# A change to a kernel

A Trainium2 kernel in Tile. Each change is traced through the code before it is run; then its result is given, and at the end why.

## The inputs

From the reference program:

~~~python
kernel_name = 'mk_audio_tower_d1_tok_aud1d512_c5a754'
~~~

The reference program's inputs, by name, type and shape:

~~~text
x: float32 [64, 80000]
L0_attn_Wk: float32 [512, 32]
L0_attn_bk: float32 [32]
L0_attn_Wq: float32 [512, 32]
L0_attn_bq: float32 [32]
L0_attn_Wv: float32 [512, 512]
L0_attn_bv: float32 [512]
L0_attn_set_weights: float32 [4]
L0_attn_pos_freqs: float32 [8]
L0_attn_Wg: float32 [512, 512]
L0_attn_bg: float32 [512]
L0_attn_pos_weight: float32 [1]
L0_attn_Wo: float32 [512, 512]
L0_attn_bo: float32 [512]
L0_ffn_Wg: float32 [512, 16]
L0_ffn_bg: float32 [16]
L0_ffn_We: float32 [16, 512, 512]
L0_ffn_be: float32 [16, 512]
~~~

## The kernel

This version passes the check below.

~~~python
import math
from contextlib import ExitStack
from itertools import chain
import numpy as np
import concourse.bacc as bacc
import concourse.bass as bass
import concourse.tile as tile
from concourse import mybir
from concourse._compat import with_exitstack
from concourse.bass_utils import run_bass_kernel_spmd
from concourse.masks import make_identity
F32 = mybir.dt.float32
I32 = mybir.dt.int32
AF = mybir.ActivationFunctionType
ALU = mybir.AluOpType
AX = mybir.AxisListType
B, L, D = 64, 157, 512
T_IN = 80000
P = 128
C = D // P
H = D // 2
GB = 4
NG = B // GB
LP = 160
Q = P // GB
NM = LP // Q
TAIL = NM - 1
SLOT = [0, 1, 3, 4, 2]
HT = P // 2
HN = HT + 2 * P
LT = L - Q * TAIL
SETS, PLANES = 4, 8
F = SETS * PLANES
E = 16
EPS = 1e-5
PI = math.pi
ROUND = 1.5 * 2.0**23
SEES = [(0, LP), (Q, LP), (2 * Q, LP), (2 * Q, LP), (2 * Q, 3 * Q)]
START = [sum(hi - lo for lo, hi in SEES[:n]) for n in range(NM)]
NS = sum(hi - lo for lo, hi in SEES)
ORDER = [TAIL, *range(TAIL)]
@with_exitstack
def audio_tower(ctx: ExitStack, tc: tile.TileContext, a, out):
    nc = tc.nc
    ctx.enter_context(tc.manual_schedule())
    pool = lambda name, bufs, **kw: ctx.enter_context(tc.tile_pool(name=name, bufs=bufs, **kw))
    const = pool("const", 1)
    p1 = pool("p1", 1)
    p2 = pool("p2", 2)
    small = pool("small", 8)
    ps_mm = pool("ps_mm", 3, space=bass.MemoryType.PSUM)
    ps_tr = pool("ps_tr", 2, space=bass.MemoryType.PSUM)
    def load(name, shape, src=None):
        t = const.tile(shape, F32, name=name, tag=name)
        nc.sync.dma_start(out=t, in_=a[name] if src is None else src)
        return t
    def psum():
        return ps_mm.tile([P, 2, 512], F32, tag="mm", name="mm")
    def bank():
        return ps_tr.tile([P, 512], F32, tag="tr", name="tr")
    S = [{} for _ in range(NG)]
    sub = lambda *x: nc.vector.tensor_tensor(*x, ALU.subtract)
    add = lambda *x: nc.vector.tensor_tensor(*x, ALU.add)
    def half(x, m):
        return x[:, :, HN * m : HN * (m + 1)]
    def tile_of(x, n):
        return x[..., P * SLOT[n] : P * (SLOT[n] + 1)]
    def load_half(g, m):
        if g < NG:
            if m == 0:
                S[g]["xT"] = p1.tile([P, C, 2 * HN], F32, tag="xT", name="xT", bufs=2)
            nc.sync.dma_start(out=half(S[g]["xT"], m), in_=a["frames"][g, m])
    def fold_once(g, m, engine=nc.gpsimd):
        if g < NG:
            ft = half(S[g]["xT"], m)
            even = p2.tile([P, 2, HN], F32, tag="even", name="even")
            add(even, ft[:, :2], ft[:, 2:])
            engine.tensor_tensor(ft[:, :2], ft[:, :2], ft[:, 2:], ALU.subtract)
            S[g]["even", m] = even
    def fold_twice(g, m):
        if g < NG:
            ft, even = half(S[g]["xT"], m), S[g].pop(("even", m))
            add(ft[:, 2], even[:, 0], even[:, 1])
            sub(ft[:, 3], even[:, 0], even[:, 1])
            for n in range(2):
                to, by = ft[:, n], ft[:, 1 - n]
                nc.vector.scalar_tensor_tensor(to, by, lift[:, n : n + 1], to, ALU.mult, ALU.add)
    load_half(0, 0)
    dct_e = load("dct_e", [P, 2, P])
    trig_o = load("trig_o", [P, 2, P + 1])
    lift = load("lift", [P, 2])
    load_half(0, 1)
    def load_raw(name, n):
        t = p1.tile([P, C, n], F32, tag="we", name=name, bufs=GB)
        nc.sync.dma_start(out=t, in_=a[name])
        return t
    raw_v = load_raw("wv", D)
    tables = p1.tile([P, 6, P], F32, tag="we", name="tables", bufs=GB)
    nc.sync.dma_start(out=tables, in_=a["tables"])
    raw_kq = load_raw("wkq", 2 * F)
    bv = load("bv", [P, D], a["bv"].partition_broadcast(P))
    raw_g = load_raw("wg", D)
    freqs = load("freqs", [2 * PLANES, 1])
    ptrig = load("ptrig", [2 * PLANES, 3])
    pos = load("pos", [2 * PLANES, LP])
    posw = load("posw", [P, 1], a["posw"].partition_broadcast(P))
    setw = load("setw", [2 * F, SETS], a["setw"].partition_broadcast(2 * F))
    setsel = load("setsel", [2 * F, SETS])
    hbg = load("hbg", [P, C], a["bg"])
    bkq = load("bkq", [P, 1])
    bo = load("bo", [P, D], a["bo"].partition_broadcast(P))
    hmask = load("hmask", [P, NS])
    load_half(1, 0)
    load_half(1, 1)
    wo = load("wo", [P, C, D])
    rwg = load("rwg", [P, C, Q])
    rbg = load("rbg", [P, GB, E], a["rbg"].partition_broadcast(P))
    revexp = load("revexp", [P, GB, E])
    rowbase = load("rowbase", [P, 3])
    wv = const.tile([P, C, D], F32, name="wv", tag="wv")
    wg = const.tile([P, C, D], F32, name="wg", tag="wg")
    wkq = const.tile([P, C, 2 * F], F32, name="wkq", tag="wkq")
    ident = const.tile([P, P], F32, name="ident", tag="ident")
    make_identity(nc, ident)
    mean = const.tile([P, P], F32, name="mean", tag="mean")
    nc.gpsimd.memset(mean, 1.0 / D)
    power = const.tile([P, 1], F32, name="power", tag="power")
    nc.gpsimd.memset(power, -0.5)
    quarter = const.tile([P, 1], F32, name="quarter", tag="quarter")
    nc.gpsimd.memset(quarter, PI / 2)
    def warm(n):
        ps = bank()
        for _ in range(n):
            nc.tensor.matmul(ps[:, :P], ident, ident, start=True, stop=True)
    def through_dct(raw, to, n, summed=False):
        if summed:
            total = p1.tile([P, 2, n], F32, tag="x2T", name="total")
            nc.gpsimd.tensor_tensor(total, raw[:, :2], raw[:, 2:], ALU.add)
            nc.gpsimd.tensor_tensor(total[:, 0], total[:, 0], total[:, 1], ALU.add)
            yield
        ps = bank()[:, :n]
        if summed:
            nc.tensor.matmul(ps, mean, total[:, 0], start=True, stop=True)
        else:
            for c in range(C):
                nc.tensor.matmul(ps, mean, raw[:, c], start=(c == 0), stop=(c == C - 1))
        sub(raw, raw, ps.unsqueeze(1).to_broadcast([P, C, n]))
        yield
        for k, parts in enumerate((((0, 1), (1, 3)), ((2, 1), (3, 3)), ((4, 0),), ((5, 2),))):
            if k % 2 == 0:
                ps = psum()
            for i, (table, r) in enumerate(parts):
                nc.tensor.matmul(
                    ps[:, k % 2, :n], tables[:, table], raw[:, r], start=(i == 0), stop=(i == len(parts) - 1)
                )
            if k % 2:
                nc.scalar.copy(to[:, k - 1 : k + 1], ps[:, :, :n])
                yield
    def statistics(h):
        st = small.tile([P, 6], F32, tag="st", name="st")
        nc.vector.bn_stats(st, h)
        mv = small.tile([P, 2], F32, tag="mv", name="mv")
        nc.vector.bn_aggr(mv, st)
        rstd = small.tile([P, 1], F32, tag="rstd", name="rstd")
        nc.gpsimd.tensor_scalar(rstd, mv[:, 1:2], EPS, None, ALU.add)
        nc.gpsimd.tensor_tensor(rstd, rstd, power, ALU.pow)
        shift = small.tile([P, 1], F32, tag="shift", name="shift")
        nc.gpsimd.tensor_scalar(shift, mv[:, 0:1], rstd, -1.0, ALU.mult, ALU.mult)
        return rstd, shift
    def by_tokens(ps, x, n, w):
        for c in range(C):
            nc.tensor.matmul(ps, tile_of(x[:, c], n), w[:, c, :], start=(c == 0), stop=(c == C - 1))
        return ps
    def embed(g, n):
        s = S[g]
        if n == 0:
            s["res"] = {}
            s["res2"] = []
        h = psum()
        h, odd = h[:, 0, :], h[:, 1, :].rearrange("p (n j) -> p n j", n=2)
        by_r = h.rearrange("p (j r) -> p r j", r=4)
        ft = tile_of(s["xT"], n)
        for i in range(2):
            nc.tensor.matmul(by_r[:, 2 * i, :], ft[:, 2 + i], dct_e[:, i, :], start=True, stop=True)
        for i in range(2):
            nc.tensor.matmul(odd[:, i, : P + 1], ft[:, i], trig_o[:, i, :], start=True, stop=True)
        s["h", n] = h, odd
    def embed_statistics(g, n):
        s = S[g]
        h, odd = s.pop(("h", n))
        by_r = h.rearrange("p (j r) -> p r j", r=4)
        sines = p2.tile([P, P + 1], F32, tag="sines", name="sines")
        nc.scalar.copy(sines, odd[:, 1, : P + 1])
        add(by_r[:, 1, :], odd[:, 0, :P], sines[:, :P])
        sub(by_r[:, 3, :], odd[:, 0, 1 : P + 1], sines[:, 1 : P + 1])
        rstd, shift = statistics(h)
        rstd1 = small.tile([P, 1], F32, tag="rstd1", name="rstd1")
        nc.gpsimd.tensor_scalar(rstd1, rstd, 1.0, None, ALU.add)
        s["rstd", n] = rstd
        s["st", n] = h, shift, rstd1
    def embed_res(g, n):
        s = S[g]
        h, shift, rstd1 = s.pop(("st", n))
        if n == TAIL:
            r = p1.tile([P, D], F32, tag="res_t", name="res_t", bufs=2)
        else:
            if n % 2 == 0:
                s["res2"].append(p1.tile([P, 2, D], F32, tag="res", name="res", bufs=5))
            r = s["res2"][-1][:, n % 2, :]
        nc.scalar.activation(r, h, AF.Identity, bias=shift, scale=rstd1)
        s["res"][n] = r
    def add_bo(g, n):
        r = S[g]["res"][n]
        nc.gpsimd.tensor_tensor(r, r, bo, ALU.add)
    def spread(g, n):
        s = S[g]
        tr = bank()[:, :P]
        nc.tensor.transpose(tr, s["rstd", n].to_broadcast([P, P]), ident)
        x = tile_of(s["xT"], n)
        nc.vector.tensor_tensor(x, x, tr.unsqueeze(1).to_broadcast([P, C, P]), ALU.mult)
    def quarters(w):
        return [[w[:, 2 * k : 2 * k + 2, n * H : (n + 1) * H] for n in range(2)] for k in range(2)]
    def weight_sums(w, t):
        (b11, b12), (b21, b22) = quarters(w)
        sub(t[0], b12, b11)
        yield
        sub(t[1], b22, t[0])
        yield
        sub(t[3], b21, t[1])
        yield
        sub(t[2], b22, b12)
        yield
    def factors(w, t):
        (b11, b12), (b21, b22) = quarters(w)
        return {1: b11, 2: b21, 3: b22, 4: t[3], 5: t[0], 6: t[1], 7: t[2]}
    def halves(x):
        return [[half(x, m)[:, 2 * k : 2 * k + 2] for k in range(2)] for m in range(2)]
    def alike(first, second):
        n = 2 * P
        yield first[:, :, :n], second[:, :, -n:]
        if first.shape[2] > n:
            yield first[:, :, n:], second[:, :, :-n]
    def token_sums(g, tail=True):
        n = HN if tail else 2 * P
        blocks = S[g]["blocks"]
        (a11, a12), (a21, a22) = [[y[:, :, :n] for y in blocks[0]], [y[:, :, -n:] for y in blocks[1]]]
        S[g]["sums"] = made = [
            p1.tile([P, 2, HN], F32, tag=f"sum{i}", name="sum")[:, :, :n] for i in range(4)
        ]
        for (to, x), (_, y) in zip(alike(made[0], a21), alike(made[0], a22)):
            add(to, x, y)
        yield
        sub(made[1], made[0], a11)
        yield
        for (to, y), (x, _) in zip(alike(made[2], a21), alike(a11, a21)):
            sub(to, x, y)
        yield
        sub(made[3], a12, made[1])
        yield
    def operand(g, i):
        (a11, a12), (a21, a22) = S[g]["blocks"]
        return {1: a11, 2: a12, 4: a22}[i] if i in (1, 2, 4) else S[g]["sums"][{3: 3, 5: 0, 6: 1, 7: 2}[i]]
    PRODUCTS = (1, 2, 6, 7, 5, 3, 4)
    def product(g, i, fac):
        ps = psum()[:, 0, :].rearrange("p (b n) -> p b n", b=2)
        x, w = operand(g, i), fac[i]
        lhs = x[:, :, -2 * P :] if i == 4 else x[:, :, : 2 * P]
        for b in range(2):
            for c in range(2):
                nc.tensor.matmul(
                    ps[:, b, :], lhs[:, c, P * b : P * (b + 1)], w[:, c, :], start=(c == 0), stop=(c == 1)
                )
        return ps
    def gather(i, ps, c):
        (c11, c12), (c21, c22) = c
        if i == 1:
            nc.scalar.copy(c12, ps)
        elif i == 2:
            add(c11, ps, c12)
        elif i == 7:
            for (x, to), (y, _) in zip(alike(ps, c21), alike(c12, c21)):
                add(to, x, y)
        elif i == 5:
            add(c12, ps, c12)
            for (x, to), (_, y) in zip(alike(ps, c22), alike(ps, c21)):
                add(to, x, y)
        elif i == 4:
            add(c21, ps, c21)
        else:
            add(c12, ps, c12)
    def value_buffer(g, n):
        s = S[g]
        if n == TAIL:
            s["v", n] = p1.tile([P, D], F32, tag="v_t", name="v_t")
        else:
            s["v2", n // 2] = v = p1.tile([P, 2, D], F32, tag="v", name="v", bufs=2)
            for b in range(2):
                s["v", n + b] = v[:, b, :]
    def value(g, n):
        s = S[g]
        s["vps", n] = by_tokens(psum()[:, 0, :], s["xT"], n, wv)
    def keep_value(g, n):
        s = S[g]
        if n % 2 == 0:
            value_buffer(g, n)
        ps = s.pop(("vps", n))
        if g == 0:
            nc.vector.scalar_tensor_tensor(s["v", n], ps, s["rstd", n], bv, ALU.mult, ALU.add)
        else:
            add(s["v", n], ps, bv)
    def value_product(g, i):
        S[g]["ps"] = i, product(g, i, fac_v)
    def keep_product(g):
        s = S[g]
        i, ps = s.pop("ps")
        if i == 1:
            value_buffer(g, 0)
            value_buffer(g, 2)
        gather(i, ps, [[s["v2", m][:, :, n : n + H] for n in (0, H)] for m in range(2)])
    def add_bv(g, m):
        v = S[g]["v2", m]
        nc.gpsimd.tensor_tensor(v, v, bv.unsqueeze(1).to_broadcast([P, 2, D]), ALU.add)
    sigp = const.tile([P, 1], F32, name="sigp", tag="sigp")
    sigp2 = const.tile([P, 1], F32, name="sigp2", tag="sigp2")
    wvec = const.tile([2 * F, 1], F32, name="wvec", tag="wvec")
    pf = const.tile([2 * PLANES, NM, Q], F32, name="pf", tag="pf")
    kf = const.tile([P, NM, GB, Q], F32, name="kf", tag="kf")
    qf = const.tile([P, NM, GB, Q], F32, name="qf", tag="qf")
    att = const.tile([P, 2, NS], F32, name="att", tag="att")
    share = const.tile([P, NS], F32, name="share", tag="share")
    def constants():
        nc.vector.tensor_scalar(hbg, hbg, 0.5, None, ALU.mult)
        sw = lambda name, n: small.tile([2 * F, n], F32, tag=name, name=name, bufs=1)
        mx, ex, sm, rs, pk = sw("sw1", 1), sw("sw2", SETS), sw("sw3", 1), sw("sw4", 1), sw("sw5", 1)
        nc.vector.tensor_reduce(mx, setw, AX.X, ALU.max)
        nc.vector.tensor_scalar(ex, setw, mx, None, ALU.subtract)
        nc.scalar.activation(ex, ex, AF.Exp)
        nc.scalar.activation(sigp, posw, AF.Tanh, scale=0.5)
        turns = p2.tile([2 * PLANES, LP], F32, tag="even", name="turns")
        nc.vector.tensor_scalar(turns, pos, freqs, None, ALU.mult)
        for _ in range(2):
            whole = p2.tile([2 * PLANES, LP], F32, tag="be", name="whole")
            nc.vector.tensor_scalar(whole, turns, ROUND, ROUND, ALU.add, ALU.subtract)
            rest = p2.tile([2 * PLANES, LP], F32, tag="even", name="rest")
            nc.vector.tensor_tensor(rest, turns, whole, ALU.subtract)
            turns = rest
        folded = p2.tile([2 * PLANES, LP], F32, tag="be", name="folded")
        nc.vector.scalar_tensor_tensor(folded, turns, ptrig[:, 0:1], turns, ALU.mult, ALU.max)
        nc.scalar.activation(pf, folded.rearrange("p (s t) -> p s t", t=Q), AF.Sin, bias=ptrig[:, 2:3], scale=ptrig[:, 1:2])
        nc.gpsimd.memset(kf[2 * F :], 0.0)
        nc.gpsimd.memset(qf[2 * F :], 0.0)
        yield
        nc.vector.tensor_reduce(sm, ex, AX.X, ALU.add)
        nc.vector.reciprocal(rs, sm)
        nc.vector.tensor_tensor(ex, ex, setsel, ALU.mult)
        nc.vector.tensor_reduce(pk, ex, AX.X, ALU.add)
        nc.vector.tensor_tensor(wvec, pk, rs, ALU.mult)
        nc.vector.tensor_scalar(sigp2, sigp, 1.0, None, ALU.add)
        nc.vector.tensor_scalar(sigp, sigp, 0.5, 0.5, ALU.mult, ALU.add)
        yield
        ps = bank()
        for n in range(NM):
            lo, hi = SEES[n]
            for i in range(GB):
                to = ps[Q * i : Q * (i + 1), START[n] : START[n] + hi - lo]
                nc.tensor.matmul(to, pf[:, SLOT[n]], pf[:, lo // Q : hi // Q], start=True, stop=True)
        nc.vector.scalar_tensor_tensor(share, ps[:, :NS], sigp2, hmask, ALU.mult, ALU.mult)
        yield
        rows = slice(2 * F, 2 * F + 2 * PLANES)
        for i in range(GB):
            nc.gpsimd.tensor_copy(kf[rows, :, i], pf)
            nc.vector.tensor_scalar(qf[rows, :, i], pf, sigp[: 2 * PLANES], -1.0, ALU.mult, ALU.mult)
        yield
    all_v = t_v = const.tile([P, 4, 2, H], F32, name="t_v", tag="t_v")
    t_o = const.tile([P, 4, 2, H], F32, name="t_o", tag="t_o")
    t_g = const.tile([P, 3, 2, H], F32, name="t_g", tag="t_g")
    t_g = [t_g[:, 0], t_g[:, 1], quarters(wg)[0][1], t_g[:, 2]]
    t_v, t_o = ([x[:, i] for i in range(4)] for x in (t_v, t_o))
    fac_v, fac_g, fac_o = factors(wv, t_v), factors(wg, t_g), factors(wo, t_o)
    def by_halves(ps):
        return ps[:, :, :HN]
    def project(g):
        s = S[g]
        ps = psum()[:, 0, :]
        for c in range(C):
            for k in range(2):
                nc.tensor.matmul(
                    ps[2 * F * k : 2 * F * (k + 1), :HN],
                    wkq[:, c, :],
                    half(s["xT"], k)[:, c],
                    start=(c == 0),
                    stop=(c == C - 1),
                )
        s["u"] = u = p1.tile([P, 2, HN], F32, tag="gT", name="u")
        nc.scalar.activation(u[:, 0], ps[:, :HN], AF.Tanh, bias=bkq)
    def fold_phases(g):
        u = S[g]["u"]
        nc.vector.scalar_tensor_tensor(u[:, 1], u[:, 0], -1.0, u[:, 0], ALU.mult, ALU.max)
    def phasors(g):
        u = S[g].pop("u")
        for n, to in ((0, kf), (1, qf)):
            for k in range(2):
                rows = slice(2 * F * k + F * n, 2 * F * k + F * (n + 1))
                to_k = to.rearrange("p s b t -> p (s b t)")[:, HN * k : HN * (k + 1)]
                nc.scalar.activation(to_k[F : 2 * F], u[rows, 0], AF.Sin, scale=PI)
                nc.scalar.activation(to_k[:F], u[rows, 1], AF.Sin, bias=quarter[rows], scale=-PI)
    def weigh():
        nc.vector.tensor_scalar(qf[: 2 * F], qf[: 2 * F], wvec, None, ALU.mult)
    def gate_part(g, o):
        s = S[g]
        if o == 0:
            s["gT"] = p1.tile([P, C, 2 * HN], F32, tag="gT", name="gT")
        ps = psum()
        for k in range(2):
            for c in range(C):
                nc.tensor.matmul(
                    ps[:, k, :HN],
                    wg[:, c, o * P : (o + 1) * P],
                    half(s["xT"], k)[:, c],
                    start=(c == 0),
                    stop=(c == C - 1),
                )
        to = s["gT"][:, o].rearrange("p (m t) -> p m t", m=2)
        nc.scalar.activation(to, by_halves(ps), AF.Tanh, bias=hbg[:, o : o + 1], scale=0.5)
    def gate_product(g, i):
        s = S[g]
        if i == 1:
            s["gT"] = p1.tile([P, C, 2 * HN], F32, tag="gT", name="gT")
        ps, rhs, w = psum(), operand(g, i), fac_g[i]
        for o in range(2):
            for c in range(2):
                nc.tensor.matmul(
                    ps[:, o, :HN], w[:, c, o * P : (o + 1) * P], rhs[:, c], start=(c == 0), stop=(c == 1)
                )
        part = halves(s["gT"])
        gather(i, by_halves(ps), part)
        for k, m, n in ((2, 0, 0), (5, 1, 1), (3, 0, 1), (4, 1, 0)):
            if k == i:
                for o in range(2):
                    to = part[m][n][:, o]
                    c = 2 * n + o
                    nc.scalar.activation(to, to, AF.Tanh, bias=hbg[:, c : c + 1], scale=0.5)
    def scores(g):
        ps = bank()
        for n in range(NM):
            lo, hi = SEES[n]
            for i in range(GB):
                to = ps[Q * i : Q * (i + 1), START[n] : START[n] + hi - lo]
                nc.tensor.matmul(to, kf[:, SLOT[n], i], qf[:, lo // Q : hi // Q, i], start=True, stop=True)
        nc.vector.tensor_tensor(att[:, 0], ps[:, :NS], hmask, ALU.mult)
        nc.vector.tensor_tensor(att[:, 1], att[:, 0], share, ALU.add)
    def read(g, c):
        s = S[g]
        if c % 2 == 0:
            parts = [psum(), psum()]
        else:
            parts = [psum(), bank().unsqueeze(1), bank().unsqueeze(1)]
        banks = [ps[:, b, : 2 * LP] for ps in parts for b in range(ps.shape[1])]
        for n in range(NM):
            for i in range(GB):
                q = slice(Q * i, Q * (i + 1))
                lo, hi = SEES[n]
                to = banks[i].rearrange("p (s t) -> p s t", s=2)[:, :, lo:hi]
                by = att[q, :, START[n] : START[n] + hi - lo]
                nc.tensor.matmul(
                    to, s["v", n][q, c * P : (c + 1) * P], by, start=(n == 0), stop=(n == TAIL)
                )
        i = 0
        for ps in parts:
            of = slice(i, i + ps.shape[1])
            i = of.stop
            r = ps[:, :, : 2 * LP].rearrange("p b (s n t) -> p b s n t", s=2, n=NM)
            th = s["gT"][:, c].rearrange("p (n b t) -> p b n t", n=NM, b=GB)[:, of]
            for n, op in enumerate((ALU.mult, ALU.add)):
                nc.vector.tensor_tensor(th, r[:, :, n], th, op)
    def output_product(g, i):
        s = S[g]
        ps = product(g, i, fac_o)
        (r11, r12), (r21, r22) = ([r[:, :, n : n + H] for n in (0, H)] for r in s["res2"])
        more = lambda to, x: nc.gpsimd.tensor_tensor(to, to, x, ALU.add)
        if i == 1:
            s["u"] = u = p2.tile([P, 2, H], F32, tag="u", name="u")
            nc.scalar.copy(u, ps)
        u = s["u"]
        if i in (1, 2):
            add(r11, ps, r11)
        elif i == 6:
            add(u, ps, u)
            more(r12, u)
        elif i == 5:
            add(r12, ps, r12)
            add(r22, ps, r22)
        elif i == 7:
            add(u, ps, u)
            more(r21, u)
            more(r22, u)
        elif i == 3:
            add(r12, ps, r12)
        else:
            add(r21, ps, r21)
    def output_tail(g):
        s = S[g]
        r = s["res"][TAIL]
        add(r, by_tokens(psum()[:, 0, :], s["gT"], TAIL, wo), r)
    def statistics2(g, n):
        s = S[g]
        s["st2", n] = statistics(s["res"][n])
    def normal2(g, n):
        s = S[g]
        if n == TAIL:
            x = p1.tile([P, D], F32, tag="v_t", name="x2_t")
        else:
            if n % 2 == 0:
                s["x22"] = p1.tile([P, 2, D], F32, tag="v", name="x2", bufs=2)
            x = s["x22"][:, n % 2, :]
        rstd, shift = s.pop(("st2", n))
        nc.scalar.activation(x, s["res"][n], AF.Identity, bias=shift, scale=rstd)
        s["x2", n] = x
    def turn_x2(g, n, copy=nc.scalar.copy):
        s = S[g]
        if n == TAIL:
            if g + 1 < NG:
                s["x2T"] = p1.tile([P, C, GB, LP], F32, tag="x2T", name="x2T")
            else:
                x = p1.tile([P, C, 2 * HN], F32, tag="xT", name="x2T_last", bufs=2)
                s["x2T"] = x.rearrange("p c (b t) -> p c b t", b=GB)
        x, tr = s.pop(("x2", n)), bank()
        for c in range(C):
            nc.tensor.transpose(tr[:, c * P : (c + 1) * P], x[:, c * P : (c + 1) * P], ident)
        copy(s["x2T"][:, :, :, Q * n : Q * (n + 1)], tr.rearrange("p (c b t) -> p c b t", c=C, b=GB))
    def route(g):
        s = S[g]
        s["each"] = ps = bank()
        for c in range(C):
            for b in range(GB):
                nc.tensor.matmul(
                    ps[Q * b : Q * (b + 1), :L], rwg[:, c, :], s["x2T"][:, c, b, :L], start=(c == 0), stop=(c == C - 1)
                )
    def route_sum(g):
        s = S[g]
        s["tot"] = tot = p2.tile([P, 1], F32, tag="tot", name="tot")
        nc.vector.tensor_reduce(tot, s.pop("each")[:, :L], AX.X, ALU.add)
    def route_spread(g):
        s = S[g]
        s["all"] = ps = bank()
        nc.tensor.matmul(ps[:, :P], s.pop("tot").to_broadcast([P, P]), ident, start=True, stop=True)
    t = lambda name, shape, dt=F32: p2.tile(shape, dt, tag=name, name=name)
    wide = [P, GB, E]
    over = lambda x: x.unsqueeze(2).to_broadcast(wide)
    def pick(g):
        s = S[g]
        lg = s.pop("all")[:, :P].rearrange("p (b e) -> p b e", b=GB)[:, :, :E]
        s["logit"] = logit = t("logit", wide)
        nc.vector.scalar_tensor_tensor(logit, lg, 1.0 / L, rbg, ALU.mult, ALU.add)
        s["top"] = top = t("top", [P, GB])
        nc.vector.tensor_reduce(top, logit, AX.X, ALU.max)
        score = t("score", wide)
        nc.vector.tensor_tensor(score, logit, over(top), ALU.is_equal)
        nc.vector.tensor_tensor(score, score, revexp, ALU.mult)
        s["rev"] = rev = t("rev", [P, GB])
        nc.vector.tensor_reduce(rev, score, AX.X, ALU.max)
    def fetch(g, rooms=(), parts=1):
        s = S[g]
        ws = [
            rooms[b] if b < len(rooms) else p1.tile([P, C * D], F32, tag="we", name="we", bufs=GB) for b in range(GB)
        ]
        n = C * D // parts
        of = a["we"].rearrange("r (k n) -> (r k) n", k=parts)
        for k in range(parts):
            rows = t("rows", [P, GB], I32)
            base = rowbase[:, parts + k - 1 : parts + k]
            nc.vector.tensor_scalar(rows, s["rev"], float(-P * parts), base, ALU.mult, ALU.add)
            for b in range(GB):
                nc.gpsimd.indirect_dma_start(
                    out=ws[b][:, n * k : n * (k + 1)],
                    out_offset=None,
                    in_=of,
                    in_offset=bass.IndirectOffsetOnAxis(ap=rows[:, b : b + 1], axis=0),
                )
        s["ws"] = [w.rearrange("p (c o) -> p c o", c=C) for w in ws]
    def pick_gate(g):
        s = S[g]
        logit, top, rev = (s.pop(k) for k in ("logit", "top", "rev"))
        nc.vector.tensor_tensor(logit, logit, over(top), ALU.subtract)
        nc.scalar.activation(logit, logit, AF.Exp)
        expf = t("expf", [P, 1])
        for i in range(GB):
            q = slice(Q * i, Q * (i + 1))
            nc.vector.tensor_scalar(expf[q], rev[q, i : i + 1], -1.0, float(E), ALU.mult, ALU.add)
        s["expi"] = expi = t("expi", [P, 1], I32)
        nc.vector.tensor_copy(expi, expf)
        den = t("den", [P, 1])
        for i in range(GB):
            q = slice(Q * i, Q * (i + 1))
            nc.vector.tensor_reduce(den[q], logit[q, i], AX.X, ALU.add)
        s["gate"] = gate = t("gate", [P, 1])
        nc.vector.reciprocal(gate, den)
    def bias(g):
        s = S[g]
        s["be"] = be = p2.tile([P, D], F32, tag="be", name="be")
        nc.gpsimd.indirect_dma_start(
            out=be,
            out_offset=None,
            in_=a["be"],
            in_offset=bass.IndirectOffsetOnAxis(ap=s["expi"], axis=0),
        )
    def add_bias(g, n):
        s = S[g]
        nc.vector.scalar_tensor_tensor(s["res"][n], s["be"], s["gate"], s["res"][n], ALU.mult, ALU.add)
    def expert_chunk(g, n, c, ps):
        s = S[g]
        for i in range(GB):
            nc.tensor.matmul(
                ps[Q * i : Q * (i + 1), :],
                s["x2T"][:, c, i, Q * n : Q * (n + 1)],
                s["ws"][i][:, c, :],
                start=(c == 0),
                stop=(c == C - 1),
            )
    def expert_out(g, n, ps):
        s = S[g]
        o = s["res"][n]
        nc.vector.scalar_tensor_tensor(o, ps, s["gate"], o, ALU.mult, ALU.add)
        for i in range(GB):
            for lo, hi in ((0, Q),) if n < TAIL else ((0, Q // 2), (Q // 2, LT)):
                queue = nc.sync if g + 1 < NG or i % 2 == 0 else nc.scalar
                queue.dma_start(out=out[GB * g + i, Q * n + lo : Q * n + hi, :], in_=o[Q * i + lo : Q * i + hi, :])
    def expert(g, n, between=lambda c: None):
        ps = bank() if g + 2 < NG else psum()[:, 0, :]
        for c in range(C):
            between(c)
            expert_chunk(g, n, c, ps)
        expert_out(g, n, ps)
    def first_values():
        consts = constants()
        turn_v = through_dct(raw_v, wv, D)
        turn_kq = through_dct(raw_kq, wkq, 2 * F)
        turn_g = through_dct(raw_g, wg, D, summed=True)
        def embedded(n):
            embed_statistics(0, n)
            embed_res(0, n)
        warm(20)
        for m in range(2):
            fold_once(0, m, nc.vector)
            fold_twice(0, m)
        embed(0, 0)
        embed(0, 1)
        embedded(0)
        next(turn_v)
        embed(0, 2)
        embedded(1)
        next(turn_v)
        embedded(2)
        next(turn_v)
        value(0, 0)
        embed(0, 3)
        keep_value(0, 0)
        embedded(3)
        value(0, 1)
        spread(0, 0)
        embed(0, TAIL)
        keep_value(0, 1)
        embedded(TAIL)
        next(turn_g)
        next(turn_kq)
        value(0, 2)
        spread(0, 1)
        next(turn_kq)
        next(turn_kq)
        keep_value(0, 2)
        value(0, 3)
        spread(0, 2)
        next(consts)
        keep_value(0, 3)
        value(0, TAIL)
        spread(0, 3)
        keep_value(0, TAIL)
        spread(0, TAIL)
        fold_once(1, 0)
        next(turn_g)
        project(0)
        fold_phases(0)
        next(turn_g)
        next(consts)
        fold_twice(1, 0)
        fold_once(1, 1)
        phasors(0)
        next(turn_g)
        next(consts)
        next(consts)
        weigh()
        fold_twice(1, 1)
    def first_gate():
        made = chain(weight_sums(wo, t_o), weight_sums(wv, t_v), weight_sums(wg, t_g))
        for n in range(NM):
            embed(1, n)
            embed_statistics(1, n)
            embed_res(1, n)
            add_bo(0, n)
            if n > 0:
                spread(1, n - 1)
            if n < C:
                gate_part(0, n)
                for _ in range(3):
                    next(made)
            if n == 1:
                scores(0)
        spread(1, TAIL)
        load_half(2, 0)
        load_half(2, 1)
    def project_and_values(g):
        turn_x2(g - 1, TAIL)
        project(g)
        turn_x2(g - 1, 2)
        normal2(g - 1, 0)
        normal2(g - 1, 1)
        S[g]["blocks"] = halves(S[g]["xT"])
        made = token_sums(g)
        next(made)
        turn_x2(g - 1, 3)
        fold_phases(g)
        next(made)
        value_product(g, 1)
        turn_x2(g - 1, 0)
        keep_product(g)
        next(made)
        value_product(g, 2)
        turn_x2(g - 1, 1)
        next(made)
        keep_product(g)
        value_product(g, 6)
        phasors(g)
        keep_product(g)
        fold_once(g + 1, 0)
        value_product(g, 7)
        keep_product(g)
        route(g - 1)
        route_sum(g - 1)
        value_product(g, 5)
        keep_product(g)
        route_spread(g - 1)
        pick(g - 1)
        fetch(g - 1)
        value(g, TAIL)
        weigh()
        pick_gate(g - 1)
        keep_value(g, TAIL)
        value_product(g, 3)
        keep_product(g)
        value_product(g, 4)
        fold_twice(g + 1, 0)
        keep_product(g)
    def gate(g):
        bias(g - 1)
        fold_once(g + 1, 1)
        for n, i in enumerate(PRODUCTS):
            gate_product(g, i)
            if n == 1:
                scores(g)
            elif n == 4:
                fold_twice(g + 1, 1)
    def experts_and_embedding(g):
        new = g + 1
        def embedded(n):
            embed_statistics(new, n)
            embed_res(new, n)
        add_bias(g - 1, TAIL)
        expert(g - 1, TAIL)
        embed(new, 0)
        embed(new, 1)
        embedded(0)
        embedded(1)
        add_bv(g, 0)
        add_bias(g - 1, 0)
        load_half(g + 2, 0)
        load_half(g + 2, 1)
        expert(g - 1, 0)
        embed(new, 2)
        spread(new, 0)
        embedded(2)
        spread(new, 1)
        add_bias(g - 1, 1)
        expert(g - 1, 1)
        embed(new, 3)
        embed(new, TAIL)
        spread(new, 2)
        embedded(3)
        embedded(TAIL)
        add_bv(g, 1)
        add_bias(g - 1, 2)
        expert(g - 1, 2)
        spread(new, 3)
        add_bias(g - 1, 3)
        spread(new, TAIL)
        expert(g - 1, 3)
    def attention(g):
        ahead = g + 1 < NG
        if ahead and g > 0:
            for n in range(NM):
                add_bo(g + 1, n)
        for c in range(C):
            read(g, c)
        S[g]["blocks"] = halves(S[g]["gT"])
        made = token_sums(g, tail=False)
        if g == 0:
            for n in range(NM):
                add_bo(1, n)
        for i in (1, 2, 4, 6, 7, 5, 3):
            output_product(g, i)
            if i == 1:
                next(made)
                next(made)
                output_tail(g)
                statistics2(g, TAIL)
            elif i in (2, 4):
                next(made)
                if i == 4:
                    normal2(g, TAIL)
            elif i == 5:
                for n in (2, 3):
                    statistics2(g, n)
        for n in (0, 1):
            statistics2(g, n)
        normal2(g, 2)
        normal2(g, 3)
    for g in range(NG):
        if g == 0:
            first_values()
            first_gate()
        else:
            project_and_values(g)
            gate(g)
            if g + 1 < NG:
                experts_and_embedding(g)
            else:
                add_bv(g, 0)
                add_bv(g, 1)
        attention(g)
    g = NG - 1
    add_bias(g - 1, ORDER[0])
    expert(g - 1, ORDER[0])
    turn_x2(g, TAIL, nc.vector.tensor_copy)
    turn_x2(g, 2)
    normal2(g, 0)
    turn_x2(g, 3, nc.vector.tensor_copy)
    normal2(g, 1)
    def routes(c):
        if c == 1:
            turn_x2(g, 0)
        elif c == 2:
            turn_x2(g, 1, nc.vector.tensor_copy)
        elif c == 3:
            route(g)
            route_sum(g)
    def picks(c):
        if c == 1:
            route_spread(g)
            pick(g)
    add_bias(g - 1, ORDER[1])
    expert(g - 1, ORDER[1], routes)
    add_bias(g - 1, ORDER[2])
    expert(g - 1, ORDER[2], picks)
    spare = p1.tile([P, C, 2 * HN], F32, tag="xT", name="spare", bufs=2)
    flat = [x.rearrange("p c o -> p (c o)") for x in (wv, wg, spare)]
    flat[2] = flat[2][:, : C * D]
    fetch(g, [*flat, all_v.rearrange("p i c o -> p (i c o)")], parts=2)
    pick_gate(g)
    bias(g)
    for n in (3, 4):
        add_bias(g - 1, ORDER[n])
        expert(g - 1, ORDER[n])
    banks = [ps[:, k, :] for ps in [psum() for _ in range(3)] for k in range(2)]
    for c in range(C):
        for n in range(NM):
            if c == 0:
                add_bias(g, n)
            expert_chunk(g, n, c, banks[n])
            if c == C - 1:
                expert_out(g, n, banks[n])
def _constants():
    k = np.arange(D)[:, None].astype(np.float64)
    t = np.arange(D)[None, :].astype(np.float64)
    dct = np.cos(np.pi * (2.0 * t + 1.0) * k / (2.0 * D))
    scale = np.full((D, 1), np.sqrt(2.0 / D))
    scale[0, 0] = np.sqrt(1.0 / D)
    dct = (scale * dct).astype(np.float32)
    ahead = slice(0, P)
    angle = np.pi * (2.0 * np.arange(P)[:, None] + 1.0) / (2.0 * D)
    j = np.arange(P + 1)[None, :]
    cosines = np.sqrt(2.0 / D) * np.cos(angle) * np.where(j < P, np.cos(4 * j * angle), 0.0)
    sines = np.sqrt(2.0 / D) / np.cos(angle) * np.sin(4 * j * angle)
    tables = [cosines[:, :P].T, cosines[:, 1:].T, sines[:, :P].T, -sines[:, 1:].T, dct[0::4, ahead], dct[2::4, ahead]]
    def trig(half, n, turn):
        rows = np.array([[-1.0, -turn, PI / 2]] * half + [[1.0, turn, 0.0]] * half)
        return np.tile(rows, (n, 1)).astype(np.float32)
    at = np.concatenate([np.arange(Q * n, Q * (n + 1)) for n in np.argsort(SLOT)])
    norm = 1.0 / np.sqrt(np.float64(PLANES) * (at + 1))
    causal = (np.arange(LP)[:, None] <= at[None, :]) * norm[None, :] * (at < L)[None, :]
    causal[L:] = 0.0
    masks = [causal[Q * n : Q * (n + 1), lo:hi] for n, (lo, hi) in enumerate(SEES)]
    setsel = np.tile(np.repeat(np.eye(SETS), PLANES, axis=0), (2, 1))
    f = lambda x: np.ascontiguousarray(x, dtype=np.float32)
    return {
        "dct_e": f(np.stack([dct[0::4, ahead].T, dct[2::4, ahead].T], axis=1)),
        "trig_o": f(np.stack([cosines, sines], axis=1)),
        "tables": f(np.stack(tables, axis=1)),
        "lift": f(np.concatenate([np.tan(angle), -np.sin(angle) * np.cos(angle)], axis=1)),
        "ptrig": trig(PLANES, 1, 2 * PI),
        "pos": f(np.tile(at, (2 * PLANES, 1))),
        "hmask": f(0.5 * np.tile(np.concatenate(masks, axis=1), (GB, 1))),
        "setsel": f(setsel),
        "revexp": f(np.tile(E - np.arange(E), (P, GB, 1))),
        "rowbase": f(np.stack([n * (np.arange(P) + P * E) + k for n, k in ((1, 0), (2, 0), (2, 1))], axis=1)),
    }
def _rows(w):
    return np.ascontiguousarray(w.reshape(C, P, w.shape[-1]).transpose(1, 0, 2))
def _fourths(w):
    return np.ascontiguousarray(w.reshape(P, C, w.shape[-1]))
def _frames(x):
    x = np.pad(x, [(0, 0), (0, LP * D - T_IN)]).reshape(NG, GB, NM, Q, C, P)
    x = np.stack([x[..., 0, :], x[..., 1, ::-1], x[..., 3, ::-1], x[..., 2, :]], axis=4)
    x = x[:, :, np.argsort(SLOT)].transpose(0, 5, 4, 2, 1, 3).reshape(NG, P, C, 2, HN)
    return np.ascontiguousarray(x.transpose(0, 3, 1, 2, 4))
def kernel(**inputs):
    w = {k.removeprefix("L0_"): np.asarray(v) for k, v in inputs.items()}
    wk, wq, bk, bq = (w[f"attn_{k}"] for k in ("Wk", "Wq", "bk", "bq"))
    arrays = {
        "frames": _frames(w["x"]),
        "wkq": _fourths(np.concatenate([wk, wq], axis=1)),
        "bkq": np.concatenate([bk, bq, bk, bq])[:, None],
        "setw": w["attn_set_weights"],
        "wv": _fourths(w["attn_Wv"]),
        "bv": w["attn_bv"],
        "wg": _fourths(w["attn_Wg"]),
        "bg": np.ascontiguousarray(w["attn_bg"].reshape(C, P).T),
        "freqs": np.concatenate([w["attn_pos_freqs"]] * 2)[:, None],
        "posw": w["attn_pos_weight"],
        "wo": _rows(w["attn_Wo"]),
        "bo": w["attn_bo"],
        "rwg": _rows(np.pad(w["ffn_Wg"], [(0, 0), (0, Q - E)])),
        "rbg": np.tile(w["ffn_bg"], (GB, 1)),
        "we": np.ascontiguousarray(w["ffn_We"].reshape(E, C, P, D).transpose(0, 2, 1, 3)).reshape(
            E * P, C * D
        ),
        "be": w["ffn_be"],
        **_constants(),
    }
    nc = bacc.Bacc("TRN2", target_bir_lowering=False, num_devices=1)
    aps = {
        k: nc.dram_tensor(f"in_{k}", v.shape, mybir.dt.from_np(v.dtype), kind="ExternalInput").ap()
        for k, v in arrays.items()
    }
    out = nc.dram_tensor("out", (B, L, D), F32, kind="ExternalOutput").ap()
    with tile.TileContext(nc) as tc:
        audio_tower(tc, aps, out)
    r = run_bass_kernel_spmd(nc, [{f"in_{k}": v for k, v in arrays.items()}], core_ids=[0])
    return r.results[0]["out"]
~~~

## The check

Each version is built for the chip and then run in the instruction-level simulator with its race detector on. The run must end, and the outputs must be finite and agree with the reference within bounds. A version can fail by a data race, a semaphore race, a deadlock, NaN or inf, wrong values, a read of memory that it has not written, or a refusal by the build. The simulator fills memory that was never written with NaN and refuses most reads of bytes that still belong to an earlier tile. Tile gives a tile its slot at its first write; tiles of one tag take their slots in the order in which the code first writes them, while other ready work may be reordered; a deadlock over slots is found when the kernel is built.

## Change 1, to the kernel above

~~~diff
--- before.py
+++ after.py
@@ -197,6 +197,7 @@
         rstd1 = small.tile([P, 1], F32, tag="rstd1", name="rstd1")
         nc.gpsimd.tensor_scalar(rstd1, rstd, 1.0, None, ALU.add)
         s["rstd", n] = rstd
+        s["room", n] = odd.rearrange("p n j -> p (n j)")[:, :P]
         s["st", n] = h, shift, rstd1
     def embed_res(g, n):
         s = S[g]
@@ -214,7 +215,7 @@
         nc.gpsimd.tensor_tensor(r, r, bo, ALU.add)
     def spread(g, n):
         s = S[g]
-        tr = bank()[:, :P]
+        tr = s.pop(("room", n))
         nc.tensor.transpose(tr, s["rstd", n].to_broadcast([P, P]), ident)
         x = tile_of(s["xT"], n)
         nc.vector.tensor_tensor(x, x, tr.unsqueeze(1).to_broadcast([P, C, P]), ALU.mult)
@@ -492,8 +493,8 @@
             add(r22, ps, r22)
         elif i == 7:
             add(u, ps, u)
+            more(r22, u)
             more(r21, u)
-            more(r22, u)
         elif i == 3:
             add(r12, ps, r12)
         else:
@@ -768,31 +769,36 @@
         expert(g - 1, TAIL)
         embed(new, 0)
         embed(new, 1)
-        embedded(0)
-        embedded(1)
+        embed_statistics(new, 0)
+        embed_statistics(new, 1)
+        add_bias(g - 1, 0)
+        embed_res(new, 0)
+        embed_res(new, 1)
         add_bv(g, 0)
-        add_bias(g - 1, 0)
         load_half(g + 2, 0)
         load_half(g + 2, 1)
         expert(g - 1, 0)
+        spread(new, 0)
+        spread(new, 1)
         embed(new, 2)
-        spread(new, 0)
-        embedded(2)
-        spread(new, 1)
+        embed_statistics(new, 2)
+        embed_res(new, 2)
         add_bias(g - 1, 1)
+        add_bv(g, 1)
         expert(g - 1, 1)
         embed(new, 3)
         embed(new, TAIL)
+        embed_statistics(new, 3)
         spread(new, 2)
-        embedded(3)
-        embedded(TAIL)
-        add_bv(g, 1)
+        embed_statistics(new, TAIL)
+        embed_res(new, 3)
+        embed_res(new, TAIL)
         add_bias(g - 1, 2)
         expert(g - 1, 2)
         spread(new, 3)
         add_bias(g - 1, 3)
+        expert(g - 1, 3)
         spread(new, TAIL)
-        expert(g - 1, 3)
     def attention(g):
         ahead = g + 1 < NG
         if ahead and g > 0:
@@ -805,16 +811,16 @@
         if g == 0:
             for n in range(NM):
                 add_bo(1, n)
-        for i in (1, 2, 4, 6, 7, 5, 3):
+        for i in (1, 2, 6, 7, 4, 5, 3):
             output_product(g, i)
             if i == 1:
                 next(made)
                 next(made)
                 output_tail(g)
                 statistics2(g, TAIL)
-            elif i in (2, 4):
+            elif i in (2, 6):
                 next(made)
-                if i == 4:
+                if i == 6:
                     normal2(g, TAIL)
             elif i == 5:
                 for n in (2, 3):
@@ -869,7 +875,7 @@
     for n in (3, 4):
         add_bias(g - 1, ORDER[n])
         expert(g - 1, ORDER[n])
-    banks = [ps[:, k, :] for ps in [psum() for _ in range(3)] for k in range(2)]
+    banks = [*(psum()[:, 0, :] for _ in range(3)), bank(), bank()]
     for c in range(C):
         for n in range(NM):
             if c == 0:
~~~

### Trace

1. Hunks in order.
 - `embed_statistics`: stores `s["room", n]`, the first P columns of `odd`, which is the second bank of the "mm" PSUM tile that `embed` took.
 - `spread`: its transpose target becomes that room instead of a "tr" bank.
 - `output_product`, i == 7: the two `more` calls on GpSimd swap.
 - `experts_and_embedding`: `embed_statistics`, `embed_res`, `add_bias`, `add_bv`, `spread` and `expert` calls are reordered.
 - `attention`: product order becomes 1, 2, 6, 7, 4, 5, 3, and the third `next(made)` plus `normal2(g, TAIL)` move to i == 6.
 - Tail: `banks` becomes three "mm" tiles (half 0) plus two "tr" tiles.

2. Shape and legality of the room. `h = psum()` is [P, 2, 512]; `odd = h[:, 1, :]` viewed as n=2, j=256. Flattening back gives 512 contiguous columns, and `[:, :P]` gives 128 fp32 columns, 512 bytes, inside one bank. The transpose is fp32 with ident, so output and input dtype agree. The VectorE multiply `tensor_tensor(x, x, tr..., mult)` has one PSUM input, which the Trainium skill's PSUM page allows. This closes as legal.

3. Does the room overwrite live data? Readers of `odd` are `nc.scalar.copy(sines, odd[:, 1, ...])`, `add(by_r[:, 1, :], odd[:, 0, :P], ...)` and `sub(by_r[:, 3, :], odd[:, 0, 1 : P + 1], ...)`. All come before `spread` in the code, and they are tracked accesses to the same tile, so the transpose waits for them. The h half is in the other bank. The values are therefore intact.

4. Lifetime of the room. The release of an "mm" tile depends on all of its accessors. Before the change, the last accessor of embed's tile was `nc.scalar.activation(r, h, ...)` in `embed_res`. Now it is the VectorE multiply in `spread`. Pool `ps_mm` has 3 slots. The question is whether three such tiles can be held while a fourth "mm" tile is needed before any `spread` can finish.

5. Hand run of `first_values`, g = 0, "mm" first writes in order.
 - `warm(20)` uses a "tr" bank.
 - `embed(0, 0)`: mm #1, slot A.
 - `embed(0, 1)`: mm #2, slot B.
 - `embedded(0)`: statistics and residual of tile 0; room 0 stored.
 - `next(turn_v)`: a "tr" bank for the mean, then `sub(raw, ...)`, yield.
 - `embed(0, 2)`: mm #3, slot C.
 - `embedded(1)`.
 - `next(turn_v)`: k = 0 runs `ps = psum()`, mm #4, first written by the tables matmul.
 mm #4 needs A, B or C. In the old code A was free after `embed_res(0, 0)`. Now A waits for `spread(0, 0)`, B for `spread(0, 1)`, C for `spread(0, 2)`, all traced later.

6. Could the tile scheduling pull `spread(0, 0)` ahead of mm #4? By data, its transpose needs only `s["rstd", 0]`, ident and room 0. But the tile also waits for the multiply, which reads `tr` and writes `x = tile_of(s["xT"], 0)`. Earlier in the code, `value(0, 0)` reads the same bytes through `by_tokens(..., s["xT"], n, wv)`: `tile_of(x[:, c], n)` is the stationary operand. The multiply must come after those reads, as the g == 0 branch of `keep_value` relies on unscaled xT. So the multiply of `spread(0, 0)` follows `value(0, 0)`.

7. What `value(0, 0)` needs: `wv` as `turn_v` writes it, through `nc.scalar.copy(to[:, k - 1 : k + 1], ps[:, :, :n])` out of mm #4 and mm #5, and its own `psum()`, mm #6. So the chain is: mm #4 needs a slot; slot A needs the multiply of `spread(0, 0)`; that needs `value(0, 0)`; that needs mm #4. This closes a cycle through slot A.

8. The same for B and C. `spread(0, 1)` multiplies tile_of(xT, 1), read by `value(0, 1)`, traced before it; `spread(0, 2)` multiplies the columns read by `value(0, 2)`. Both value calls read `wv`, hence also need mm #4. All three slots are locked by the same missing tile. Tiles of one tag are first written in code order, so mm #6 cannot overtake mm #4. In plain program order under `manual_schedule`, TensorE simply stops at the tables matmul, with all three transposes behind it. Reordering gives no way out either.

9. Correction check on step 5: is the earlier order possibly rescued because `embed(0, 2)` could be late? No; it precedes mm #4 by tag order, so three embed tiles are always first. The first four "mm" tiles have no other member: `turn_g` and `turn_kq` start later, and `turn_v`'s first step uses `bank()`.

10. The remaining places, briefly. The `first_gate` loop calls `embed(1, n)`, then `spread(1, n - 1)` before `gate_part(0, n)`: only two rooms are held there, leaving one slot. In `experts_and_embedding`, `expert` runs with the index g - 1 and uses `bank()`, since (g - 1) + 2 < NG for every g with g + 1 < NG (NG = 16), so no "mm" is needed while rooms 0 and 1 are held. `embed(new, 2)` follows both spreads. Tiles 2, 3 and TAIL then hold three rooms with no fourth request until spread(new, 2). These places close.

11. The `more` swap writes r22 and r21 from the same `u`, which are disjoint outputs. Product order: i == 4 needs blocks a22 only; i == 6 uses sums[1], made at i == 1; i == 7 uses sums[2], made by `next(made)` at i == 2; i == 5 uses sums[0]; i == 3 uses sums[3], made at i == 6. In `output_product`, `u` gets P1, P6, P7 in order, and r12 gets `u` after P6, as before; r21 and r22 get it after P7. These sums are the same as before. The tail `banks`: five tiles over 3 + 2 slots, with earlier experts on `psum()` and `each`/`all` already read; this closes.

12. Weighing. The one fault is the slot cycle at mm #4 in `first_values`. It holds on every schedule and is met while slots are assigned, before any value is computed. The forecast is a deadlock over the "mm" slots, found when the kernel is built.

Verdict before the run: it deadlocks (chance of passing: 3 in 100).

### Result

The version deadlocked.

~~~text
DeadlockException: Deadlock detected!
Tile mm_241 (needed by I-242, InstMatmult from kernel.py::153) is waiting for a slot of tag 'mm' (without tag= or offset=, a tile's tag is its name) of pool 'ps_mm' (bufs=3); all of that tag's slots are held by mm_187, mm_192, mm_220.
Tile xT_682 (needed by I-683, InstDMACopy from kernel.py::72) is waiting for a slot of tag 'xT' (without tag= or offset=, a tile's tag is its name) of pool 'p1' (bufs=2); all of that tag's slots are held by xT_114, xT_75.
If the tiles on a line above must be live at the same time, raise bufs= for their tag or give some of them another tag.
  line 960, in kernel: with tile.TileContext(nc) as tc:
~~~

## Trying a fix

Steps 5 to 8 found it: mm_187, mm_192 and mm_220 are the rooms of `embed(0, 0)` to `embed(0, 2)`, and mm_241 is the tables tile. The xT_682 line follows from that. Group 0 needs its "tr" bank back; later groups can keep rooms.

~~~diff
--- before.py
+++ after.py
@@ -216,5 +216,5 @@
     def spread(g, n):
         s = S[g]
-        tr = s.pop(("room", n))
+        tr = s.pop(("room", n)) if g > 0 else bank()[:, :P]
         nc.tensor.transpose(tr, s["rstd", n].to_broadcast([P, P]), ident)
         x = tile_of(s["xT"], n)
~~~

Group 0's embed tiles again end at `embed_res`, so `first_values` has its passing PSUM order. In `first_gate` at most two embed tiles are held, beside one gate tile. In `experts_and_embedding` tiles 2, 3 and TAIL fill three slots, but the experts there use "tr" banks. The remaining risk is a fault hidden until now in the reordered experts or in the tail's three "mm" plus two "tr" banks; their counts close, so a pass is likely. Chance of passing: 88 in 100.

The patched version passed the check.

The pass confirms that taking group 0 off the rooms cures the slot cycle, with rooms kept for groups 1 to 15; the patched version was not run on a chip. No ordering edge is added beyond the kernel's earlier "tr" use. Group 0 gives up the room, so that part of the change is lost. The code shows no other place to mend. The reordered hunks passed only together, so no run tests one alone.

## Why change 1 failed

The deciding rule, that a tile's slot comes free only after all its accessors, follows from the code read with the message. Before the change `spread` wrote to a `bank()` tile, so `embed`'s tile ended at `embed_res` and its slot did not depend on the multiply that must follow `value`. That protected `first_values`, where `wv` is still being made through the same "mm" tag.

On a chip. The build stops while the instructions are being ordered, so no program exists and nothing reaches a chip.

The trace in hindsight. The forecast was right, and by the real cause. Steps 5 to 8 decided it, and they hold. One detail of step 1 is false: the call that moves from i == 4 to i == 6 is the fourth `next(made)` to run, while the third stays at i == 2, which agrees with step 11.

Step 10 found no deadlock from the rooms of the later groups. The pass supports this for groups 1 to 15, which still use rooms in the patched version, `first_gate` included. The product order and the new `banks` list, closed in step 11, stand unchanged there and passed with the rest.

To carry over. When a change adds a later access to a tile, in PSUM or in SBUF, recount that tag's slots from the tile's first write to its new last access. Check whether that access must follow work that needs another tile of the same tag, especially in a prologue that interleaves weight preparation.
